# A change to a kernel

A Trainium2 kernel in raw Bass. Each change is traced through the code before it is run; then its result is given, and at the end why.

## The inputs

From the reference program:

~~~python
kernel_name = 'mk_early_fusion_embed_d1_tok_img768_r4_8785c7'
~~~

The reference program's inputs, by name, type and shape:

~~~text
x: float32 [64, 3, 224, 224]
x_txt: int32 [64, 77]
L0_tok_W: float32 [192, 768]
L0_tok_b: float32 [192]
L0_tok_class_token: float32 [192]
L0_tok_pos_emb: float32 [197, 192]
L0_txt_emb: float32 [8000, 192]
L0_txt_Wq: float32 [64, 192]
L0_txt_bq: float32 [192]
L0_txt_Wk: float32 [64, 192]
L0_txt_bk: float32 [192]
L0_txt_Wv: float32 [64, 192]
L0_txt_bv: float32 [192]
L0_txt_Wf: float32 [192, 192]
L0_txt_bf: float32 [192]
L0_txt_g1: float32 [192]
L0_txt_b1: float32 [192]
L0_txt_g2: float32 [192]
L0_txt_b2: float32 [192]
L0_attn_Wq: float32 [192, 256]
L0_attn_Wk: float32 [192, 256]
L0_attn_Wv: float32 [192, 256]
L0_attn_Wo: float32 [256, 192]
L0_attn_Wg: float32 [192, 192]
L0_ffn_ln_w: float32 [192]
L0_ffn_w_router: float32 [192, 16]
L0_ffn_wi: float32 [16, 192, 768]
L0_ffn_wo: float32 [16, 768, 192]
~~~

## The kernel

This version passes the check below. Parts that the changes do not touch are left out, as marked.

~~~python
from contextlib import ExitStack
import numpy as np
import concourse.bass as bass
from concourse import mybir
F32 = mybir.dt.float32
I32 = mybir.dt.int32
BF16 = mybir.dt.bfloat16
ALU = mybir.AluOpType
ACT = mybir.ActivationFunctionType
AX = mybir.AxisListType
ds = bass.ds
BATCH = 64
TXT = 77
IMG = 196
SEQ = 1 + IMG + TXT
D = 192
D0, D1 = 128, 64
# ... lines 18 to 21 left out
HD = D // TH
# ... lines 23 to 25 left out
GATHERS = 4
# ... lines 27 to 30 left out
C_OFF = (0, 99, 197)
C_LEN = (99, 98, 77)
CH = 99
NC_ = 3
PADT = C_OFF[2] + CH
KD = D // 96
AH, AD = 4, 64
DIM = AH * AD
AT0, AT1, AT2 = 0, SEQ, SEQ + (SEQ - C_OFF[1])
ATW = AT2 + C_LEN[2]
EXP = 16
# ... lines 42 to 44 left out
TILES = -(-BATCH * SEQ // TILE) + EXP
# ... lines 46 to 64 left out
class Scope:
    def __init__(self, nc, ctx, prefix):
        self.nc, self.ctx, self.prefix = nc, ctx, prefix
    def sb(self, name, shape, dt=F32):
        return self.ctx.enter_context(self.nc.sbuf_tensor(f"{self.prefix}_{name}", shape, dt))
    def ps(self, name, shape, dt=F32):
        return self.ctx.enter_context(self.nc.psum_tensor(f"{self.prefix}_{name}", shape, dt))
    def sem(self, name):
        return self.ctx.enter_context(self.nc.semaphore(f"{self.prefix}_{name}"))
def text_phase(nc, io, txt, ident, sems):
    with ExitStack() as ctx:
        S = Scope(nc, ctx, "t")
        S.sem = lambda name: sems.sem(f"t_{name}")
# ... lines 78 to 83 left out
        rows = S.sb("rows", [TXT, 2, GATHERS, D])
# ... lines 85 to 87 left out
        wv = S.sb("wv", [128, D])
# ... lines 89 to 151 left out
        def _(sp):
# ... lines 153 to 156 left out
            sp.dma_start(wv[:], io["wv"]).then_inc(loaded, 16)
# ... lines 158 to 163 left out
        def _(pool):
# ... lines 165 to 167 left out
            with pool.Fori(0, BATCH // (2 * GATHERS)) as j:
                for par in range(2):
# ... lines 170 to 174 left out
                    for g in range(GATHERS):
                        pool.indirect_dma_start(
                            out=rows[:, par, g, :], out_offset=None, in_=io["emb"],
                            in_offset=bass.IndirectOffsetOnAxis(ap=ids_now[:, par, g:g + 1], axis=0),
                        ).then_inc(gathered[par], 16)
            def stage(b, par):
                pool.tensor_copy(hqk[:, par, :], h[:, 0, cols(b, 2)])
                pool.tensor_copy(hv[0:SLICE, par, :], h[0:D1, 1, cols(b, 2)]).then_inc(staged, 1)
# ... lines 183 to 190 left out
            def add(b, n, pair, par):
# ... lines 192 to 194 left out
                if par:
                    pool.tensor_tensor(share[0:D1, 2, :], o_sb[0:D1, 2, :], inv[0:D1, 2, :], ALU.mult)
                pool.tensor_tensor(share[:, par, :], o_sb[:, par, :], inv[:, par, :], ALU.mult).then_inc(shared, 1)
                pool.wait_ge(shared, n + 1)
                if par:
                    carry(pool, passed_pool)
                    pool.tensor_tensor(share[0:D1, 3, :], o_sb[D1:128, 2, :], inv[D1:128, 2, :], ALU.mult).then_inc(shifted, 1)
                    pool.wait_ge(shifted, pair)
                carry(pool, passed_pool)
                if par:
                    pool.tensor_tensor(h[0:D1, 1, cols(b - 1)], h[0:D1, 1, cols(b - 1)], share[0:D1, 2, :], ALU.add)
                    pool.tensor_tensor(h[0:D1, 1, cols(b)], h[0:D1, 1, cols(b)], share[0:D1, 3, :], ALU.add)
# ... lines 207 to 218 left out
        def _(act):
# ... lines 220 to 233 left out
            def v_relu(n, slot):
                act.wait_ge(v_projected, n + 2)
                for i in range(2):
                    v4 = ps_q[0:TXT, i * D:(i + 1) * D].rearrange("p (g two d) -> p g two d", two=2, d=HD)
                    to = v_sb[0:TXT, slot + i, :].rearrange("p (g q d) -> p g q d", q=4, d=HD)[:, :, 0:4:3, :]
                    act.activation(to, v4, ACT.Relu).then_inc(v_made, 1)
# ... lines 240 to 243 left out
            def take_o(n, par):
# ... lines 245 to 247 left out
                act.activation(o_sb[:, par:1 + 2 * par, :], o_ps[:, par:1 + 2 * par, :], ACT.Copy).then_inc(o_out, 1)
# ... lines 249 to 259 left out
            for layer in range(LAYERS):
# ... lines 261 to 269 left out
                with act.Fori(0, FSTEPS // 2) as j:
                    for par in range(2):
# ... lines 272 to 275 left out
                        act.activation(tb[0:D1, par, 1, :], h[0:D1, 1, ds(q * FCOL, FCOL)], ACT.Identity,
                                       scale=aff1[0:D1, 0, 1:2], bias=aff1[0:D1, 1, 1:2]).then_inc(t_ready, 1)
            act.wait_ge(aff2_ready, LAYERS + 1)
            with act.Fori(0, FSTEPS // 2) as j:
                for par in range(2):
# ... lines 281 to 284 left out
                    act.activation(tb[0:D1, par, 1, :], h[0:D1, 1, ds(q * FCOL, FCOL)], ACT.Identity,
                                   scale=aff2[0:D1, 0, 1:2], bias=aff2[0:D1, 1, 1:2]).then_inc(y_ready, 1)
        @block.tensor
        def _(pe):
# ... lines 289 to 291 left out
            with pe.Fori(0, BATCH // (2 * GATHERS)) as j:
                for par in range(2):
                    pe.wait_ge(gathered[par], GATHERS * (16 * j + 16))
                    for g in range(GATHERS):
                        pe.wait_ge(embedded, 2 * GATHERS * j + par * GATHERS + g + 1)
                        pe.transpose(ps_s[:, g % 2, 0:TXT], rows[:, par, g, 0:D0], ident[0:TXT, 0:TXT])
                        pe.transpose(ps_s[0:D1, g % 2, TXT:2 * TXT], rows[:, par, g, D0:D], ident[0:TXT, 0:TXT]).then_inc(rows_turned, 1)
            def project(pair, par):
                pe.wait_ge(staged, pair + 1)
                for c in range(3):
                    t = slice(2 * c * TXT, 2 * (c + 1) * TXT)
# ... lines 303 to 305 left out
            def project_v(par):
                for i in range(2):
                    pe.matmul(ps_q[0:TXT, i * D:(i + 1) * D], hv[:, par, i * TXT:(i + 1) * TXT], wv[:],
                              start=True, stop=True).then_inc(v_projected, 1)
            def keep_busy(n):
                for _ in range(n):
                    pe.matmul(ps_pt[:, 0, 0:2 * D], ident[:], wf[:].rearrange("p c d -> p (c d)"), start=True, stop=True)
            def scores(k):
                t = slice((k % 2) * TXT, (k % 2 + 1) * TXT)
                for c in range(3):
                    for r in range(4):
                        g = slice(32 * r, 32 * r + 32)
# ... lines 318 to 320 left out
            def turn_scores(par):
                for c in range(3):
                    for r in range(4):
                        head = 4 * c + r
                        mm = pe.transpose(ps_pt[0:TXT, head // 6, (head % 6) * TXT:(head % 6 + 1) * TXT], lowered[0:TXT, par, r, c, :],
                                          ident[0:TXT, 0:TXT])
                mm.then_inc(turned, 1)
            def mix(k):
                def pairs(slot, which):
                    for out in (o_ps, d_ps):
                        for i in range(2):
                            for q, (b4, g) in enumerate(which):
# ... lines 333 to 372 left out
            for layer in range(LAYERS):
# ... lines 374 to 379 left out
                with pe.Fori(0, FSTEPS // 2) as j:
                    for par in range(2):
                        pe.wait_ge(t_ready, layer * FSTEPS + 2 * j + par + 1)
                        lo, hi = tb[:, par, 0, :], tb[:, par, 1, :]
                        pe.matmul(ps_s[:, par, 0:FCOL], wf[:, 0, 0:D0], lo, start=True, stop=False)
                        pe.matmul(ps_s[:, par, 0:FCOL], wf[:, 1, 0:D0], hi, start=False, stop=True)
                        pe.matmul(ps_s[0:D1, 2 + par, 0:FCOL], wf[:, 0, D0:D], lo, start=True, stop=False)
                        pe.matmul(ps_s[0:D1, 2 + par, 0:FCOL], wf[:, 1, D0:D], hi, start=False, stop=True).then_inc(f_ready, 1)
            with pe.Fori(0, FSTEPS // 2) as j:
                for par in range(2):
                    pe.wait_ge(y_ready, 2 * j + par + 1)
                    for k in range(4):
                        t = slice(k * TXT, (k + 1) * TXT)
                        pe.wait_ge(y_stored, 8 * j + 4 * par + k + 7)
                        pe.transpose(ps_s[0:TXT, k % 2, 0:D0], tb[:, par, 0, t], ident[:])
                        pe.transpose(ps_s[0:TXT, k % 2, D0:D], tb[0:D1, par, 1, t], ident[0:D1, 0:D1]).then_inc(y_turned, 1)
        @block.vector
        def _(dve):
# ... lines 398 to 400 left out
            dve.memset(hv[D1:128, :, :], 0.0)
# ... lines 402 to 420 left out
            with dve.Fori(0, BATCH // 2) as j:
                for par in range(2):
# ... lines 423 to 426 left out
                    dve.scalar_tensor_tensor(out=h[0:D1, 1, cols(b)], in0=ps_s[0:D1, par, TXT:2 * TXT], scalar=2.0,
                                             in1=pos[0:D1, 1, :], op0=ALU.mult, op1=ALU.add).then_inc(embedded, 1)
# ... lines 429 to 431 left out
            def lower(n, par):
# ... lines 433 to 436 left out
                dve.tensor_tensor(lowered[:, par, :, :, :], s, top[:, par, :, :].unsqueeze(3).to_broadcast(wide),
# ... lines 438 to 443 left out
            def measure(quad, n):
                dve.wait_ge(added, n + 1)
                dve.bn_stats(out=stats[:, 0, ds(quad, 1), :], in_=h[:, 0, cols(4 * quad, 4)])
                dve.bn_stats(out=stats[0:D1, 1, ds(quad, 1), :], in_=h[0:D1, 1, cols(4 * quad, 4)]).then_inc(z_ready, 1)
# ... lines 448 to 454 left out
            def affine(aff, count, which, n, ready):
                dve.bn_aggr(out=mv[:, 0, :], in_=stats[:, 0, 0:count, :].rearrange("p n s -> p (n s)"))
                ch.step(dve.bn_aggr(out=mv[0:D1, 1, :], in_=stats[0:D1, 1, 0:count, :].rearrange("p n s -> p (n s)")))
# ... lines 458 to 465 left out
            for layer in range(LAYERS):
                dve.wait_ge(aff2_ready, layer + 1)
                dve.tensor_scalar(h[0:D1, 1, :], h[0:D1, 1, :], aff2[0:D1, 0, 1:2], aff2[0:D1, 1, 1:2],
                                  ALU.mult, ALU.add).then_inc(base_high, 1)
                turns(dve, layer, turn)
                dve.wait_ge(z_ready, (layer + 1) * (BATCH // 4))
                dve.sem_inc(passed_dve, 1)
                affine(aff1, BATCH // 4, 1, 2 * layer + 1, aff1_ready)
                with dve.Fori(0, FSTEPS // 2) as j:
                    for par in range(2):
                        q = 2 * j + par
                        dve.wait_ge(f_ready, layer * FSTEPS + q + 1)
                        dve.scalar_tensor_tensor(out=h[:, 0, ds(q * FCOL, FCOL)], in0=ps_s[:, par, 0:FCOL], scalar=vecs[:, 0, 0:1],
                                                 in1=tb[:, par, 0, :], op0=ALU.add, op1=ALU.add)
                        dve.scalar_tensor_tensor(out=h[0:D1, 1, ds(q * FCOL, FCOL)], in0=ps_s[0:D1, 2 + par, 0:FCOL],
                                                 scalar=vecs[0:D1, 0, 1:2], in1=tb[0:D1, par, 1, :], op0=ALU.add,
                                                 op1=ALU.add).then_inc(u_made, 1)
                        dve.wait_ge(u_made, layer * FSTEPS + q + 3)
                        dve.bn_stats(out=stats[:, 0, ds(q, 1), :], in_=h[:, 0, ds(q * FCOL, FCOL)])
                        dve.bn_stats(out=stats[0:D1, 1, ds(q, 1), :], in_=h[0:D1, 1, ds(q * FCOL, FCOL)]).then_inc(u_ready, 1)
                dve.wait_ge(u_ready, (layer + 1) * FSTEPS)
                dve.sem_inc(passed_dve, 1)
                affine(aff2, FSTEPS, 3, 2 * layer + 2, aff2_ready)
            with dve.Fori(0, BATCH // 2) as j:
                for par in range(2):
                    b = 2 * j + par
                    dve.wait_ge(y_turned, b + 1)
                    dve.tensor_copy(txt[:, ds(b, 1), :], ps_s[0:TXT, par, 0:D]).then_inc(y_stored, 1)
def carry(engine, sem):
    engine.sem_inc(sem, 1)
def fusion_phase(nc, io, out, txt, ident, rows_dram, table_dram, run, sems):
    with ExitStack() as ctx:
        S = Scope(nc, ctx, "f")
        S.sem = lambda name: sems.sem(f"f_{name}")
        xk = S.sb("patches", [128, 2, KP, 2 * CH])
# ... lines 501 to 512 stand in the diff
        ones = S.sb("ones", [CH, CH], BF16)
        rank = S.sb("rank", [CH, NC_, EXP])
        minus_half = S.sb("minus_half", [CH, NC_])
        pad_ids = S.sb("pad_ids", [128, TABLE // 128], I32)
        tid = S.sb("tid", [CH, NC_])
        tid_i = S.sb("tid_i", [CH, 2, NC_], I32)
        h = S.sb("h", [CH, 4, NC_, D])
        st1, st2 = S.sb("st1", [CH, NC_, 6]), S.sb("st2", [CH, NC_, 6])
        mv1, mv2 = S.sb("mv1", [CH, NC_, 2]), S.sb("mv2", [CH, NC_, 2])
        ve1, ve2 = S.sb("ve1", [CH, NC_]), S.sb("ve2", [CH, NC_])
# ... lines 523 to 529 stand in the diff
        va = S.sb("va", [128, 2, NC_, AH, AD + 1])
        th = S.sb("th", [CH, 2, NC_, D])
        at = S.sb("at", [128, AH, ATW])
        den, rden = S.sb("den", [CH, NC_, AH]), S.sb("rden", [CH, NC_, AH])
        o = S.sb("o", [CH, NC_, AH, AD])
        oT = S.sb("oT", [128, 2, PADT])
# ... lines 536 to 542 stand in the diff
        ranked = S.sb("ranked", [CH, NC_, EXP])
        first = S.sb("first", [CH, NC_])
        hot = S.sb("hot", [CH, NC_, EXP], BF16)
        at_cum, at_run = S.sb("at_cum", [CH, NC_, EXP]), S.sb("at_run", [CH, NC_, EXP])
        prio, place, over = (S.sb(n, [CH, NC_]) for n in ("prio", "place", "over"))
        slot0 = S.sb("slot0", [CH, NC_])
        slot = S.sb("slot", [CH, 2, NC_], I32)
        ob = S.sb("ob", [CH, 2, NC_, D])
        B = [S.ps(f"bank{n}", [128, 512]) for n in range(8)]
        loaded, made, filled = S.sem("loaded"), S.sem("made"), S.sem("filled")
        xk_in = [S.sem("xk_in0"), S.sem("xk_in1")]
        rows_out = [S.sem("rows_out0"), S.sem("rows_out1")]
        slots_out = [S.sem("slots_out0"), S.sem("slots_out1")]
        (tok_done, h_ready, text_ready, var1, rstd1, ln1, xT_turned, xT_lo, xT_hi, qk_done, qk_read, fm,
         vg_done, vg_ready, at_done, masked, num_done, o_ready, oT_turned, oT_ready, oT_high, y_done, h2_ready,
         var2, rstd2, rms_ready, l_ready, normed, base_ready, nT_turned, nT_ready, lg_done, ex_in, ex_ready,
         rp_ready, hot_ready, cum_done, slots_ready, ob_ready, pool_chain, chain, passed_dve, passed_pool) = (S.sem(n) for n in (
             "tok_done", "h_ready", "text_ready", "var1", "rstd1", "ln1", "xT_turned", "xT_lo", "xT_hi", "qk_done",
             "qk_read", "fm", "vg_done", "vg_ready", "at_done", "masked", "num_done", "o_ready", "oT_turned", "oT_ready", "oT_high",
             "y_done", "h2_ready", "var2", "rstd2", "rms_ready", "l_ready", "normed", "base_ready", "nT_turned",
             "nT_ready", "lg_done", "ex_in", "ex_ready", "rp_ready", "hot_ready", "cum_done", "slots_ready", "ob_ready",
             "pool_chain", "chain", "passed_dve", "passed_pool"))
        LOADS = 12
        MADE = 14
        def turns(engine, turn):
            for i in range(8):
                turn(i, i % 4, True, i >= 1, i >= 2, i >= 3, i >= 4)
            with engine.Fori(0, BATCH // 4 - 3) as j:
                for k in range(4):
                    turn(4 * j + 8 + k, k, True, True, True, True, True)
            for i in range(BATCH - 4, BATCH + 4):
# ... lines 574 to 576 left out
        rows_v = rows_dram.rearrange("(b t) n -> b t n", t=SEQ)
        @block.sync
        def _(sp):
# ... lines 580 to 582 left out
            for t, n in ((wq, "a_wq"), (wk, "a_wk"), (wv, "a_wv"), (wg, "a_wg")):
                sp.dma_start(t[:], io[n]).then_inc(loaded, 16)
            sp.dma_start(wo[:], io["a_wo"].rearrange("(k p) n -> p k n", p=128)).then_inc(loaded, 16)
            sp.dma_start(wr[:], io["w_router"]).then_inc(loaded, 16)
# ... lines 587 to 591 left out
            def load_patches(b, p2):
                sp.wait_ge(tok_done, b + 1)
                carry(sp, passed_sp)
                sp.dma_start(xk[:, p2, :, :].rearrange("p k t -> p (k t)"),
                             io["patches"][ds(b, 1), :, :].rearrange("b p n -> (b p) n")).then_inc(xk_in[p2], 16)
            def store_rows(b, q):
                sp.wait_ge(ob_ready, b + 1)
                carry(sp, passed_sp)
                for n in range(NC_):
                    rows = slice(0, C_LEN[n])
                    sp.dma_start(rows_v[ds(b, 1), C_OFF[n]:C_OFF[n] + C_LEN[n], :].rearrange("b t n -> (b t) n"),
                                 rt[rows, q, n, :]).then_inc(rows_out[q], 16)
                    sp.dma_start(out[ds(b, 1), C_OFF[n]:C_OFF[n] + C_LEN[n], :].rearrange("b t n -> (b t) n"),
                                 ob[rows, q, n, :]).then_inc(rows_out[q], 16)
# ... lines 606 to 619 left out
        def _(pool):
# ... lines 621 to 623 left out
            for t in (xT, qk, oT, nT, rt, at):
# ... lines 625 to 633 left out
            def turn(i, p4, a, b1, b2, c, d):
                p2 = p4 % 2
# ... lines 636 to 650 left out
                if c:
                    q = 1 - p2
                    pool.wait_ge(normed, i - 2)
                    pool.tensor_tensor(rt[:, q, :, D:2 * D], h[:, (p4 + 1) % 4, :, :], ln2[:], ALU.add).then_inc(base_ready, 1)
                if d:
                    pool.wait_ge(slots_ready, i - 2)
                    carry(pool, passed_pool)
                    for n in range(NC_):
                        rows = slice(0, C_LEN[n])
                        pool.indirect_dma_start(
                            out=table_dram, out_offset=bass.IndirectOffsetOnAxis(ap=slot[rows, p2, n:n + 1], axis=0),
                            in_=tid_i[rows, p2, n:n + 1], in_offset=None,
                            bounds_check=EXP * REGION - 1, oob_is_err=False).then_inc(slots_out[p2], 16)
                if c:
                    q = 1 - p2
# ... lines 666 to 671 left out
                    pool.tensor_tensor(ob[:, q, :, :], ob[:, q, :, :], rt[:, q, :, D:2 * D], ALU.add).then_inc(ob_ready, 1)
            PER = 4
            for i in range(8):
                turn(i, i % 4, True, i >= 1, i >= 2, i >= 3, i >= 4)
            done = ch.n
            with pool.Fori(0, BATCH // 4 - 3) as j:
                for k in range(4):
                    ch.base, ch.n = done + (4 * j + k) * PER, 0
                    turn(4 * j + 8 + k, k, True, True, True, True, True)
                    assert ch.n == PER, ch.n
            ch.base, ch.n = done + (BATCH - 12) * PER, 0
            for i in range(BATCH - 4, BATCH + 4):
                turn(i, i % 4, i < BATCH, i - 1 < BATCH, i - 2 < BATCH, i - 3 < BATCH, True)
            for q in range(2):
                pool.wait_ge(slots_out[q], 16 * NC_ * (BATCH // 2))
        @block.scalar
        def _(act):
            act.wait_ge(made, MADE)
            def turn(i, p4, a, b1, b2, c, d):
                p2 = p4 % 2
                if a:
                    if not isinstance(i, int) or i >= 4:
                        act.wait_ge(l_ready, i - 3)
                        act.wait_ge(base_ready, i - 3)
                    act.activation(h[0:TXT, p4, 2, :], txt[:, ds(i, 1), :].rearrange("p b n -> p (b n)"), ACT.Copy).then_inc(text_ready, 1)
                if b1:
                    q = 1 - p2
                    for n in range(4):
                        act.wait_ge(qk_done, 4 * (i - 1) + n + 1)
                        act.wait_ge(fm, 4 * (i - 1) + n + 1)
                        act.activation(e_sb[:, n, :], B[3 + n][:, 0:SEQ], ACT.Exp)
# ... lines 703 to 710 stand in the diff
                    act.wait_ge(vg_done, 4 * (i - 1) + 2)
                    act.activation(va[0:CH, q, 2, :, 0:AD], B[4][0:CH, 0:DIM].rearrange("p (h e) -> p h e", h=AH), ACT.Copy).then_inc(vg_ready, 1)
                    act.wait_ge(vg_done, 4 * (i - 1) + 3)
                    act.activation(th[:, q, 0:2, :], B[5][0:CH, 0:2 * D].rearrange("p (c n) -> p c n", c=2), ACT.Tanh, scale=0.5).then_inc(vg_ready, 1)
                    act.wait_ge(vg_done, 4 * (i - 1) + 4)
# ... lines 716 to 722 stand in the diff
                if c:
                    act.wait_ge(ex_in, i - 2)
                    act.activation(ex[:], less[:], ACT.Exp).then_inc(ex_ready, 1)
            turns(act, turn)
        @block.tensor
        def _(pe):
            pe.wait_ge(loaded, 16 * LOADS)
            pe.wait_ge(made, MADE)
            pe.sem_inc(tok_done, 2)
            def tokens(i, p2, part):
                if part == 0:
                    pe.wait_ge(h_ready, i + 1)
                    pe.wait_ge(xk_in[p2], 16 * ((i - p2) // 2) + 16 if isinstance(i, int) else 8 * (i - p2) + 16)
                n, runs = ((0, range(0, KP // 2)), (0, range(KP // 2, KP)), (1, range(KP)))[part]
                for k in runs:
                    mm = pe.matmul(B[0][0:CH, n * D:(n + 1) * D], xk[:, p2, k, n * CH:(n + 1) * CH], wt[:, k, :],
                                   start=(k == 0), stop=(k == KP - 1))
# ... lines 740 to 749 stand in the diff
                for g in range(2):
                    for part in range(2):
                        for r in range(2):
                            n = 4 * g + 2 * part + r
                            bank = B[3 + n % 4]
                            if n >= 4:
                                pe.wait_ge(masked, 8 * m + n - 3)
                            elif projected:
                                pe.wait_ge(qk_read, 4 * (m + 1) + n + 1)
                            kh = qk[AD * r:AD * r + AD, p2, 2 + g, :]
                            qh = qk[AD * r:AD * r + AD, p2, g, :]
                            if part == 0:
                                mm = pe.matmul(bank[0:CH, 0:SEQ], kh[:, 0:CH], qh[:, 0:SEQ], start=True, stop=True)
                            else:
                                w1 = SEQ - C_OFF[1]
                                pe.matmul(bank[0:CH, 0:w1], kh[:, C_OFF[1]:C_OFF[1] + CH], qh[:, C_OFF[1]:SEQ], start=True, stop=True)
                                mm = pe.matmul(bank[0:CH, w1:w1 + C_LEN[2]], kh[:, C_OFF[2]:PADT], qh[:, C_OFF[2]:SEQ],
                                               start=True, stop=True)
                            mm.then_inc(at_done, 1)
            def queries_keys(m, p2, attended, finished):
                pe.wait_ge(xT_lo, m + 1)
                pe.wait_ge(xT_hi, m + 1)
                if finished:
# ... lines 773 to 794 stand in the diff
                    pe.wait_ge(vg_ready, 4 * m + 4)
                for n in range(NC_):
                    if projected:
                        pe.wait_ge(vg_ready, 4 * m + 5 + n)
                    for hh in range(AH):
                        for jj in range(n + 1):
                            at0 = (AT0, AT1, AT2)[jj] + C_OFF[n] - C_OFF[jj]
                            mm = pe.matmul(B[3 + n][0:C_LEN[n], hh * (AD + 1):(hh + 1) * (AD + 1)],
                                           at[:, hh, at0:at0 + C_LEN[n]], va[:, p2, jj, hh, :],
                                           start=(jj == 0), stop=(jj == n))
                    mm.then_inc(num_done, 1)
            def counts(m):
                pe.wait_ge(hot_ready, m + 1)
                for n in range(NC_):
                    for jj in range(n + 1):
                        w = tri if jj == n else ones
                        pe.matmul(B[7][0:CH, n * EXP:(n + 1) * EXP], w[0:C_LEN[jj], :], hot[0:C_LEN[jj], jj, :],
                                  start=(jj == 0), stop=(jj == n))
                for jj in range(NC_):
                    mm = pe.matmul(B[7][0:CH, NC_ * EXP:(NC_ + 1) * EXP], ones[0:C_LEN[jj], :], hot[0:C_LEN[jj], jj, :],
                                   start=(jj == 0), stop=(jj == NC_ - 1))
                mm.then_inc(cum_done, 1)
            def turn(i, p4, a, b1, b2, c, d):
                p2 = p4 % 2
                q2 = 1 - p2
                following = not isinstance(i, int) or i + 1 < BATCH
                if isinstance(i, int) and i == 0:
                    tokens(0, 0, 0)
                    tokens(0, 0, 1)
                if a:
                    tokens(i, p2, 2)
                if b1:
                    queries_keys(i - 1, q2, attended=b2, finished=c)
                if b2:
                    if c and not b1:
                        pe.wait_ge(h2_ready, i - 2)
                    attend(i - 2, p2, projected=b1)
# ... lines 832 to 834 left out
                if b1:
                    values_gate(i - 1, q2, attended=b2)
                if b2:
                    numerators(i - 2, p2, projected=b1)
                if c:
                    pe.wait_ge(nT_ready, i - 2)
                    pe.wait_ge(slots_ready, i - 2)
                    for n in range(NC_):
                        for k in range(KD):
                            mm = pe.matmul(B[7][0:CH, n * EXP:(n + 1) * EXP], nT[:, k, C_OFF[n]:C_OFF[n] + CH], wr[:, k, :],
                                           start=(k == 0), stop=(k == KD - 1))
# ... lines 846 to 851 left out
                if b2:
                    pe.wait_ge(o_ready, i - 1)
                    if a:
                        pe.wait_ge(xT_lo, i + 1)
                        pe.wait_ge(xT_hi, i + 1)
                    for k in range(2):
                        for n in range(NC_):
                            mm = pe.transpose(B[1 + k][:, C_OFF[n]:C_OFF[n] + C_LEN[n]],
                                              o[0:C_LEN[n], n, 2 * k:2 * k + 2, :].rearrange("p h e -> p (h e)"),
                                              ident[0:C_LEN[n], 0:C_LEN[n]])
# ... lines 862 to 864 left out
                if b2:
                    pe.wait_ge(oT_ready, i - 1)
                    pe.wait_ge(oT_high, i - 1)
                    for n in range(NC_):
                        bank, col = (B[6], n * D) if n < 2 else (B[3], 0)
                        for k in range(2):
                            mm = pe.matmul(bank[0:CH, col:col + D], oT[:, k, C_OFF[n]:C_OFF[n] + CH], wo[:, k, :],
# ... lines 872 to 877 left out
        def _(dve):
# ... lines 879 to 888 left out
            ch.step(dve.tensor_scalar(tid[:, 2:3], tid[:, 2:3], float(C_OFF[2] - 2 * CH - 0), None, ALU.add))
            ch.settle()
            ch.step(dve.tensor_scalar(tid[:], tid[:], -float(SEQ), None, ALU.add))
            ch.settle()
            def turn(i, p4, a, b1, b2, c, d):
                p2 = p4 % 2
                q2 = 1 - p2
                hc = (p4 + 1) % 4
                def masks(first):
                    for n in range(first, first + 4):
                        hh, part = 2 * (n // 4) + n % 2, (n % 4) // 2
                        dve.wait_ge(at_done, 8 * (i - 2) + n + 1)
                        lo, hi = (AT0, AT1) if part == 0 else (AT1, ATW)
                        dve.tensor_tensor(at[0:CH, hh, lo:hi], B[3 + n % 4][0:CH, 0:hi - lo], mask[:, lo:hi], ALU.mult).then_inc(masked, 1)
# ... lines 903 to 914 left out
                if a:
# ... lines 916 to 918 left out
                    dve.tensor_tensor(h[:, p4, 0:2, :], B[0][0:CH, 0:2 * D].rearrange("p (c n) -> p c n", c=2), posb[:],
# ... lines 920 to 939 left out
                if b1:
                    for n in range(4):
                        dve.wait_ge(qk_read, 4 * (i - 1) + n + 1)
                        dve.scalar_tensor_tensor(out=qk[:, q2, n, 0:SEQ], in0=e_sb[:, n, :], scalar=1.0, in1=r_sb[:, n, :],
# ... lines 944 to 946 left out
                if c:
                    dve.wait_ge(l_ready, i - 2)
                    dve.wait_ge(rms_ready, i - 2)
                    if not isinstance(i, int) or i >= 5:
                        dve.wait_ge(rows_out[q2], 48 * (i - 3 - (1 - p2)) if not isinstance(i, int) else 96 * ((i - 3) // 2))
# ... lines 952 to 957 left out
                if d:
                    wide = [CH, NC_, EXP]
                    cum = B[7][0:CH, 0:NC_ * EXP].rearrange("p (c e) -> p c e", c=NC_)
                    dve.wait_ge(cum_done, i - 3)
                    dve.tensor_tensor(at_cum[:], cum, hot[:], ALU.mult)
                    ch.step(dve.tensor_tensor(at_run[:], hot[:], run[:].unsqueeze(1).to_broadcast(wide), ALU.mult))
                    ch.settle()
                    dve.tensor_reduce(out=prio[:], in_=at_cum[:], axis=AX.X, op=ALU.add)
                    ch.step(dve.tensor_reduce(out=place[:], in_=at_run[:], axis=AX.X, op=ALU.add))
                    ch.step(dve.scalar_tensor_tensor(out=run[:], in0=B[7][0:CH, NC_ * EXP:(NC_ + 1) * EXP], scalar=float(CAP),
                                                     in1=run[:], op0=ALU.min, op1=ALU.add))
                    ch.step(dve.tensor_scalar(tid[:], tid[:], float(SEQ), None, ALU.add))
                    ch.settle()
                    dve.tensor_scalar(over[:], prio[:], CAP + 0.5, float(NO_ROW), ALU.is_gt, ALU.mult)
                    ch.step(dve.tensor_tensor(slot0[:], prio[:], place[:], ALU.add))
                    ch.settle()
                    if not isinstance(i, int) or i >= 6:
                        dve.wait_ge(slots_out[p2], 24 * (i - 4 - p2) if not isinstance(i, int) else 48 * ((i - 4) // 2))
                    dve.tensor_copy(tid_i[:, p2, :], tid[:])
                    dve.tensor_tensor(slot[:, p2, :], slot0[:], over[:], ALU.add).then_inc(slots_ready, 1)
                if a:
                    dve.wait_ge(rstd1, i + 1)
                    if not isinstance(i, int) or i >= 1:
                        dve.wait_ge(xT_turned, i)
                    for n in range(NC_):
                        mm = dve.tensor_scalar(ln[:, n, :], h[:, p4, n, :], mv1[:, n, 0:1], rs1[:, n:n + 1], ALU.subtract, ALU.mult)
                    mm.then_inc(ln1, 1)
                if b2:
                    for n in range(NC_):
                        dve.wait_ge(num_done, 3 * (i - 2) + n + 1)
                        num = B[3 + n][0:C_LEN[n], 0:AH * (AD + 1)].rearrange("p (h e) -> p h e", h=AH)
                        ch.step(dve.tensor_scalar(den[0:C_LEN[n], n, :], num[:, :, AD], 1e-6, None, ALU.max))
                        ch.settle()
                        ch.step(dve.reciprocal(rden[0:C_LEN[n], n, :], den[0:C_LEN[n], n, :]))
                        ch.settle()
                        mm = dve.tensor_tensor(o[0:C_LEN[n], n, :, :], num[:, :, 0:AD],
                                               rden[0:C_LEN[n], n, :].unsqueeze(2).to_broadcast([C_LEN[n], AH, AD]), ALU.mult)
# ... lines 995 to 1001 stand in the diff
                if c:
                    lg = B[7][0:CH, 0:NC_ * EXP].rearrange("p (c e) -> p c e", c=NC_)
                    wide = [CH, NC_, EXP]
                    dve.wait_ge(lg_done, i - 2)
                    ch.step(dve.tensor_reduce(out=best[:], in_=lg, axis=AX.X, op=ALU.max))
                    ch.settle()
                    dve.tensor_tensor(less[:], lg, best[:].unsqueeze(2).to_broadcast(wide), ALU.subtract).then_inc(ex_in, 1)
                    ch.step(dve.tensor_tensor(eq[:], lg, best[:].unsqueeze(2).to_broadcast(wide), ALU.is_equal))
                    ch.settle()
                    ch.step(dve.tensor_tensor(ranked[:], eq[:], rank[:], ALU.mult))
                    ch.settle()
                    ch.step(dve.tensor_reduce(out=first[:], in_=ranked[:], axis=AX.X, op=ALU.max))
                    ch.settle()
                    dve.tensor_tensor(hot[:], rank[:], first[:].unsqueeze(2).to_broadcast(wide), ALU.is_equal).then_inc(hot_ready, 1)
                    dve.wait_ge(ex_ready, i - 2)
                    ch.step(dve.tensor_reduce(out=esum[:], in_=ex[:], axis=AX.X, op=ALU.add))
                    ch.settle()
                    dve.reciprocal(rt[:, q2, :, 2 * D:2 * D + 1].rearrange("p c o -> p (c o)"), esum[:]).then_inc(rp_ready, 1)
                if b2:
                    dve.wait_ge(y_done, i - 1)
                    dve.scalar_tensor_tensor(out=gated[:, 0:2, :], in0=th[:, p2, 0:2, :], scalar=1.0,
                                             in1=B[6][0:CH, 0:2 * D].rearrange("p (c n) -> p c n", c=2), op0=ALU.add, op1=ALU.mult)
                    ch.step(dve.scalar_tensor_tensor(out=gated[:, 2, :], in0=th[:, p2, 2, :], scalar=1.0, in1=B[3][0:CH, 0:D],
                                                     op0=ALU.add, op1=ALU.mult))
                    ch.settle()
                    dve.scalar_tensor_tensor(out=h[:, (p4 + 2) % 4, :, :], in0=gated[:], scalar=0.5, in1=h[:, (p4 + 2) % 4, :, :],
                                             op0=ALU.mult, op1=ALU.add).then_inc(h2_ready, 1)
            PER = 21
            for i in range(8):
                turn(i, i % 4, True, i >= 1, i >= 2, i >= 3, i >= 4)
# ... lines 1032 to 1041 left out
def moe_phase(nc, io, out, ident, rows_dram, table_dram, run, sems):
    with ExitStack() as ctx:
        S = Scope(nc, ctx, "m")
        S.sem = lambda name: sems.sem(f"m_{name}")
# ... lines 1046 to 1063 left out
        g = S.sb("rows", [TILE, NB, ROW])
# ... lines 1065 to 1112 left out
        def _(pool):
            pool.memset(g[:], 0.0).then_inc(made, 1)
            pool.wait_ge(made, 1)
            def gather(t, j, p):
# ... lines 1117 to 1120 left out
                pool.indirect_dma_start(
                    out=g[:, p, :], out_offset=None, in_=rows_dram,
                    in_offset=bass.IndirectOffsetOnAxis(ap=idt[:, p:p + 1], axis=0),
                    bounds_check=BATCH * SEQ - 1, oob_is_err=False).then_inc(rows_in[p], 16)
            def scatter(t, p):
                pool.wait_ge(finished, t + 1)
                carry(pool, passed_pool)
                pool.indirect_dma_start(
                    out=out.rearrange("b t n -> (b t) n"), out_offset=bass.IndirectOffsetOnAxis(ap=idt[:, p:p + 1], axis=0),
                    in_=ob[:, p, :], in_offset=None,
                    bounds_check=BATCH * SEQ - 1, oob_is_err=False).then_inc(rows_out[p], 16)
# ... lines 1132 to 1148 left out
        def _(act):
# ... lines 1150 to 1156 left out
            def x_copy(t):
                act.wait_ge(x_turned, t + 1)
                act.activation(xa[:], ps_x[0][:, 0:TILE], ACT.Copy).then_inc(xa_ready, 1)
# ... lines 1160 to 1179 left out
        def _(pe):
            pe.wait_ge(loaded, 16)
            pe.wait_ge(tiles_ready, 1)
            def turn_x(t, j, p):
                pe.wait_ge(rows_in[p], 16 * j + 16)
                pe.transpose(ps_x[0][:, 0:TILE], g[:, p, 0:D0], ident[:])
                pe.transpose(ps_x[1][0:D1, 0:TILE], g[:, p, D0:D], ident[:]).then_inc(x_turned, 1)
            def up(t, j, w, seen):
# ... lines 1188 to 1192 left out
                for f in range(FC):
                    c = f % HC
                    pe.matmul(ps_u[f // HC][:, c * TILE:(c + 1) * TILE], wi[:, w, f * 128:(f + 1) * 128], xa[:],
                              start=(c == 0), stop=False, skip_group_check=True)
                pe.wait_ge(xr_ready, t + 1)
                for c in range(HC):
                    for half in range(2):
                        rows = slice(D1 * half, D1 * half + D1)
                        mm = pe.matmul(ps_u[half][:, c * TILE:(c + 1) * TILE], wi[rows, w, F + c * 128:F + (c + 1) * 128], xr[rows, :],
                                       start=False, stop=(c == HC - 1), skip_group_check=True)
# ... lines 1203 to 1232 left out
        def _(dve):
# ... lines 1234 to 1243 left out
            ch.step(dve.tensor_tensor(upto[:], below[:], nt[:].unsqueeze(1).to_broadcast([1, EXP, EXP]), ALU.mult))
# ... lines 1245 to 1248 left out
            ch.step(dve.tensor_tensor(past[:], tnum[:].unsqueeze(2).to_broadcast(w), ends[:].unsqueeze(1).to_broadcast(w), ALU.is_ge))
# ... lines 1250 to 1252 left out
            ch.step(dve.tensor_tensor(past[:], past[:], nt[:].unsqueeze(1).to_broadcast(w), ALU.mult))
# ... lines 1254 to 1271 left out
            def x_copy(t):
                dve.wait_ge(x_turned, t + 1)
                dve.tensor_copy(xr[0:D1, :], ps_x[1][0:D1, 0:TILE])
                dve.tensor_copy(xr[D1:128, :], ps_x[1][0:D1, 0:TILE]).then_inc(xr_ready, 1)
# ... lines 1276 to 1299 left out
def build(nc, io, out):
    with ExitStack() as ctx:
        S = Scope(nc, ctx, "g")
        rows_dram = nc.dram_tensor("token_rows", [BATCH * SEQ, ROW], F32, kind="Internal").ap()
        table_dram = nc.dram_tensor("expert_table", [TABLE, 1], I32, kind="Internal").ap()
        ident = S.sb("ident", [128, 128])
        run = S.sb("run", [CH, EXP])
        made = S.sem("made")
        with nc.Block() as block:
            @block.gpsimd
            def _(pool):
                pool.memset(ident[:], 0.0).then_inc(made, 1)
                pool.wait_ge(made, 1)
                pool.affine_select(out=ident[:], in_=ident[:], compare_op=ALU.not_equal, fill=1.0, base=0,
                                   pattern=[[-1, 128]], channel_multiplier=1).then_inc(made, 1)
                pool.wait_ge(made, 2)
        with ExitStack() as texts:
            txt = Scope(nc, texts, "g").sb("txt", [TXT, BATCH, D])
            text_phase(nc, io, txt, ident, S)
            fusion_phase(nc, io, out, txt, ident, rows_dram, table_dram, run, S)
        moe_phase(nc, io, out, ident, rows_dram, table_dram, run, S)
def layout(inputs):
    a = {k: np.asarray(v) for k, v in inputs.items()}
    f = np.float32
    r = {}
    r["ids"] = np.ascontiguousarray(a["x_txt"].T)
    r["emb"] = a["L0_txt_emb"]
    p, i = np.meshgrid(np.arange(TXT), np.arange(D // 2))
    pe = np.zeros((TXT, D), f)
    pe[:, ::2] = np.sin(p / 2500 ** (2 * i / D)).T
    pe[:, 1::2] = np.cos(p / 2500 ** (2 * i / D)).T
    pos = np.zeros((128, 2, TXT), f)
    pos[:, 0] = pe.T[0:D0]
    pos[0:D1, 1] = pe.T[D0:D]
    r["pos"] = pos
    wqk = np.zeros((2, SLICE, 3, 4, 32), f)
    qk_bias = np.zeros((4, 32, 2, 3), f)
    for s, n in enumerate("qk"):
        wqk[s, :, :, :, 0:HD] = a[f"L0_txt_W{n}"].reshape(SLICE, 3, 4, HD)
        qk_bias[:, 0:HD, s, :] = a[f"L0_txt_b{n}"].reshape(3, 4, HD).transpose(1, 2, 0)
    r["wqk"] = wqk.reshape(128, 3, 128)
    r["qk_bias"] = qk_bias.reshape(128, 2, 3)
    r["wv"] = np.zeros((128, D), f)
    r["wv"][0:SLICE], r["wv"][SLICE] = a["L0_txt_Wv"], a["L0_txt_bv"]
    r["Wf"] = np.zeros((128, 2, D), f)
    r["Wf"][:, 0], r["Wf"][0:D1, 1] = a["L0_txt_Wf"][0:D0], a["L0_txt_Wf"][D0:D]
    vecs = np.zeros((128, 5, 2), f)
    for n, name in enumerate(("bf", "g1", "b1", "g2", "b2")):
        vecs[:, n, 0] = a[f"L0_txt_{name}"][0:D0]
        vecs[0:D1, n, 1] = a[f"L0_txt_{name}"][D0:D]
    r["vecs"] = vecs
    r["ones"] = np.ones((1, 2 * TXT), f)
    G, P = 14, 16
    x = a["x"].reshape(BATCH, 3, G, P, G, P).transpose(0, 1, 3, 5, 2, 4).reshape(BATCH, KP, 128, IMG)
    patches = np.zeros((BATCH, 128, KP, 2 * CH), f)
    patches[:, :, :, 1:1 + IMG] = x.transpose(0, 2, 1, 3)
    r["patches"] = patches.reshape(BATCH, 128, KP * 2 * CH)
    r["w_tok"] = a["L0_tok_W"].T.reshape(KP, 128, D).transpose(1, 0, 2)
    pe = np.zeros((2 * CH, D), f)
    pe[0:1 + IMG] = a["L0_tok_pos_emb"]
    r["pos_emb"] = pe.reshape(2, CH, D).transpose(1, 0, 2)
    tb = np.zeros((2 * CH, D), f)
    tb[0] = a["L0_tok_class_token"]
    tb[1:1 + IMG] = a["L0_tok_b"]
# ... lines 1364 to 1371 stand in the diff
    r["mask"] = np.concatenate([(t[:, o:] >= s + o) & (s < n) for o, n in zip(C_OFF, C_LEN)], axis=1).astype(f)
    r["rank"] = np.broadcast_to(np.arange(EXP, 0, -1, dtype=f), (CH, NC_, EXP))
    r["below"] = np.tril(np.ones((EXP, EXP), f))[None]
    r["tnum"] = np.arange(TILES, dtype=f)[None]
    wi, wo = a["L0_ffn_wi"], a["L0_ffn_wo"]
    tail = wi[:, D0:D].reshape(EXP, D1, 2, F // 2).transpose(0, 2, 1, 3).reshape(EXP, 128, F // 2)
    r["wi"] = np.concatenate([wi[:, 0:D0], tail], axis=2)
    r["wo"] = wo.reshape(EXP, FC, 128, D).transpose(2, 0, 1, 3)
    return {k: np.ascontiguousarray(v) for k, v in r.items()}
def kernel(**inputs):
    from concourse import bacc
    from concourse.bass_utils import run_bass_kernel_spmd as run
    nc = bacc.Bacc("TRN2", target_bir_lowering=False, num_devices=1)
    arrays = layout(inputs)
    io = {k: nc.dram_tensor(f"in_{k}", v.shape, mybir.dt.from_np(v.dtype), kind="ExternalInput").ap()
          for k, v in arrays.items()}
    out = nc.dram_tensor("out", [BATCH, SEQ, D], F32, kind="ExternalOutput").ap()
    build(nc, io, out)
    r = run(nc, [{f"in_{k}": v for k, v in arrays.items()}], core_ids=[0])
    return r.results[0]["out"]
~~~

## The check

Each version is built for the chip and then run in the instruction-level simulator with its race detector on. The run must end, and the outputs must be finite and agree with the reference within bounds. A version can fail by a data race, a semaphore race, a deadlock, NaN or inf, wrong values, a read of memory that it has not written, or a refusal by the build. The simulator fills memory that was never written with NaN and refuses most reads of bytes that still belong to an earlier tile. The race detector takes semaphore waits and drains, with what follows from them, as order. Queue order serves between TensorE's matmuls and transposes, except in the row-tile case below; on another engine it does not order a compute instruction's write after an earlier compute instruction's read, whatever the distance. It also counts as data races, when nothing orders them, two engines on one PSUM bank and 32-partition quadrant, reads included; two matmuls from different row tiles of one tiling mode into one bank and quadrant; and two Pool instructions in which different Q7 cores both read or both write the same 16 partitions, the cores being counted from each operand's start partition. A wait on an engine's compute instruction covers its earlier compute instructions. Most reads of SBUF or PSUM bytes last written under another tensor's name are refused, padding included.

## Change 1, to the kernel above

~~~diff
--- before.py
+++ after.py
@@ -501,12 +501,12 @@
         wt = S.sb("w_tok", [128, KP, D])
         posb = S.sb("pos_bias", [CH, 2, D])
         bias = S.sb("bias", [CH, 2, D])
-        wq = S.sb("wq", [128, KD, DIM])
-        wk = S.sb("wk", [128, KD, DIM])
-        wv = S.sb("wv", [128, KD, DIM])
-        wg = S.sb("wg", [128, KD, D])
+        wq = S.sb("wq", [128, 2, DIM])
+        wk = S.sb("wk", [128, 2, DIM])
+        wv = S.sb("wv", [128, 2, DIM])
+        wg = S.sb("wg", [128, 2, D])
         wo = S.sb("wo", [128, DIM // 128, D])
-        wr = S.sb("wr", [128, KD, EXP])
+        wr = S.sb("wr", [128, 2, EXP])
         lnw = S.sb("lnw", [CH, D])
         mask = S.sb("mask", [CH, ATW])
         tri = S.sb("tri", [CH, CH], BF16)
@@ -523,7 +523,7 @@
         rs1, rs2, rms = S.sb("rs1", [CH, NC_]), S.sb("rs2", [CH, NC_]), S.sb("rms", [CH, NC_])
         ms1, ms2, ms3 = (S.sb(n, [CH, NC_]) for n in ("ms1", "ms2", "ms3"))
         ln = S.sb("ln", [CH, NC_, D])
-        xT = S.sb("xT", [128, 2, KD, PADT])
+        xT = S.sb("xT", [128, 2, 2, PADT])
         e_sb = S.sb("e", [128, 4, SEQ])
         r_sb = S.sb("r", [128, 4, SEQ])
         qk = S.sb("qk", [128, 2, 4, PADT])
@@ -536,7 +536,7 @@
         gated = S.sb("gated", [CH, NC_, D])
         ln2 = S.sb("ln2", [CH, NC_, D])
         rt = S.sb("rt", [CH, 2, NC_, ROW])
-        nT = S.sb("nT", [128, KD, PADT])
+        nT = S.sb("nT", [128, 2, PADT])
         best = S.sb("best", [CH, NC_])
         eq, less, ex = (S.sb(n, [CH, NC_, EXP]) for n in ("eq", "less", "ex"))
         esum = S.sb("esum", [CH, NC_])
@@ -703,8 +703,8 @@
                         act.activation(r_sb[:, n, :], B[3 + n][:, 0:SEQ], ACT.Relu).then_inc(qk_read, 1)
                 if c:
                     act.wait_ge(nT_turned, i - 2)
-                    act.activation(nT[0:96, 0, 0:SEQ], B[1][0:96, 0:SEQ], ACT.Copy)
-                    act.activation(nT[0:96, 1, 0:SEQ], B[2][0:96, 0:SEQ], ACT.Copy).then_inc(nT_ready, 1)
+                    act.activation(nT[:, 0, 0:SEQ], B[1][:, 0:SEQ], ACT.Copy)
+                    act.activation(nT[:, 1, 0:SEQ], B[2][:, 0:SEQ], ACT.Copy).then_inc(nT_ready, 1)
                 if b1:
                     act.wait_ge(vg_done, 4 * (i - 1) + 1)
                     act.activation(va[0:CH, q, 0:2, :, 0:AD], B[3][0:CH, :].rearrange("p (c h e) -> p c h e", c=2, h=AH), ACT.Copy).then_inc(vg_ready, 1)
@@ -716,7 +716,7 @@
                     act.activation(th[:, q, 2, :], B[6][0:CH, 0:D], ACT.Tanh, scale=0.5).then_inc(vg_ready, 1)
                 if a:
                     act.wait_ge(xT_turned, i + 1)
-                    act.activation(xT[0:96, p2, 0, 0:SEQ], B[1][0:96, 0:SEQ], ACT.Copy).then_inc(xT_lo, 1)
+                    act.activation(xT[:, p2, 0, 0:SEQ], B[1][:, 0:SEQ], ACT.Copy).then_inc(xT_lo, 1)
                 if b2:
                     act.wait_ge(oT_turned, i - 1)
                     act.activation(oT[:, 0, 0:SEQ], B[1][:, 0:SEQ], ACT.Copy).then_inc(oT_ready, 1)
@@ -740,10 +740,10 @@
                 if part == 2:
                     mm.then_inc(tok_done, 1)
             def turned(source):
-                for k in range(KD):
-                    for n in range(NC_):
-                        mm = pe.transpose(B[1 + k][0:96, C_OFF[n]:C_OFF[n] + C_LEN[n]],
-                                          source[0:C_LEN[n], n, 96 * k:96 * k + 96], ident[0:C_LEN[n], 0:C_LEN[n]])
+                for n in range(NC_):
+                    rows, to = slice(0, C_LEN[n]), slice(C_OFF[n], C_OFF[n] + C_LEN[n])
+                    pe.transpose(B[1][:, to], source[rows, n, 0:D0], ident[rows, rows])
+                    mm = pe.transpose(B[2][:, to], source[rows, n, D0:D].unsqueeze(1).to_broadcast([C_LEN[n], 2, D1]), ident[rows, rows])
                 return mm
             def attend(m, p2, projected):
                 pe.wait_ge(fm, 4 * m + 8)
@@ -773,22 +773,35 @@
                     pe.wait_ge(h2_ready, m - 1)
                 elif attended:
                     pe.wait_ge(vg_ready, 4 * m)
-                for n, (w, c) in enumerate(((wq, 0), (wq, 1), (wk, 0), (wk, 1))):
-                    for k in range(KD):
-                        mm = pe.matmul(B[3 + n][:, 0:SEQ], w[:, k, 128 * c:128 * c + 128], xT[:, p2, k, 0:SEQ],
-                                       start=(k == 0), stop=(k == KD - 1))
-                    mm.then_inc(qk_done, 1)
+                for w, first in ((wq, 0), (wk, 2)):
+                    for c in range(2):
+                        pe.matmul(B[3 + first + c][:, 0:SEQ], w[:, 0, 128 * c:128 * c + 128], xT[:, p2, 0, 0:SEQ],
+                                  start=True, stop=False, skip_group_check=True)
+                    for c in range(2):
+                        rows = slice(D1 * c, D1 * c + D1)
+                        pe.matmul(B[3 + first + c][:, 0:SEQ], w[rows, 1, 128 * c:128 * c + 128], xT[rows, p2, 1, 0:SEQ],
+                                  start=False, stop=True, skip_group_check=True).then_inc(qk_done, 1)
             def values_gate(m, p2, attended):
-                for n, (w, width, chunks) in enumerate(((wv, DIM, (0, 1)), (wv, DIM, (2,)), (wg, D, (0, 1)), (wg, D, (2,)))):
-                    if attended:
-                        pe.wait_ge(masked, 8 * (m - 1) + n + 5)
-                    else:
-                        pe.wait_ge(qk_read, 4 * m + n + 1)
-                    for c, cc in enumerate(chunks):
-                        for k in range(KD):
-                            mm = pe.matmul(B[3 + n][0:CH, c * width:(c + 1) * width], xT[:, p2, k, C_OFF[cc]:C_OFF[cc] + CH], w[:, k, :],
-                                           start=(k == 0), stop=(k == KD - 1))
-                    mm.then_inc(vg_done, 1)
+                parts = [(0, 0, wv, DIM, 0), (0, DIM, wv, DIM, 1), (1, 0, wv, DIM, 2), (2, 0, wg, D, 0), (2, D, wg, D, 1), (3, 0, wg, D, 2)]
+                def part(j, level, rows, start):
+                    bank, col, w, width, cc = parts[j]
+                    return pe.matmul(B[3 + bank][0:CH, col:col + width], xT[rows, p2, level, C_OFF[cc]:C_OFF[cc] + CH], w[rows, level, :],
+                                     start=start, stop=(level == 1), skip_group_check=True)
+                for j in range(6):
+                    bank, col = parts[j][0:2]
+                    if col == 0:
+                        if attended:
+                            pe.wait_ge(masked, 8 * (m - 1) + bank + 5)
+                        else:
+                            pe.wait_ge(qk_read, 4 * m + bank + 1)
+                    part(j, 0, slice(0, 128), col == 0)
+                low, high = slice(0, D1), slice(D1, 128)
+                part(0, 1, low, False)
+                part(2, 1, high, False)
+                part(1, 1, low, False).then_inc(vg_done, 2)
+                part(3, 1, high, False)
+                part(4, 1, low, False).then_inc(vg_done, 1)
+                part(5, 1, high, False).then_inc(vg_done, 1)
             def numerators(m, p2, projected):
                 pe.wait_ge(masked, 8 * m + 8)
                 if not projected:
@@ -995,7 +1008,7 @@
                     mm.then_inc(o_ready, 1)
                 if a:
                     dve.wait_ge(xT_turned, i + 1)
-                    dve.tensor_copy(xT[0:96, p2, 1, 0:SEQ], B[2][0:96, 0:SEQ]).then_inc(xT_hi, 1)
+                    dve.tensor_copy(xT[:, p2, 1, 0:SEQ], B[2][:, 0:SEQ]).then_inc(xT_hi, 1)
                 if b2:
                     dve.wait_ge(oT_turned, i - 1)
                     dve.tensor_copy(oT[:, 1, 0:SEQ], B[2][:, 0:SEQ]).then_inc(oT_high, 1)
@@ -1364,8 +1377,10 @@
     r["tok_bias"] = tb.reshape(2, CH, D).transpose(1, 0, 2)
     for n, w in (("a_wq", "L0_attn_Wq"), ("a_wk", "L0_attn_Wk"), ("a_wv", "L0_attn_Wv"), ("a_wg", "L0_attn_Wg"),
                  ("w_router", "L0_ffn_w_router")):
-        r[n] = np.zeros((128, KD, a[w].shape[1]), f)
-        r[n][0:96] = a[w].reshape(KD, 96, -1).transpose(1, 0, 2)
+        r[n] = np.zeros((128, 2, a[w].shape[1]), f)
+        r[n][:, 0], r[n][0:D1, 1] = a[w][0:D0], a[w][D0:D]
+        if n != "w_router":
+            r[n][D1:128, 1] = a[w][D0:D]
     r["a_wo"] = a["L0_attn_Wo"]
     r["ln_w"] = a["L0_ffn_ln_w"]
     s, t = np.arange(CH)[:, None], np.arange(SEQ)[None, :]
~~~

### Trace

1. The hunks in order.
- Weights `wq, wk, wv, wg, wr`, and `xT`, `nT`: the size `KD` becomes 2.
- ACT copies of `nT` and `xT` level 0: 96 partitions become 128, from B[1] and B[2].
- `turned`: per chunk, one transpose of columns 0:128 into B[1] and one of columns 128:192, broadcast twice, into B[2].
- `queries_keys`: banks 3 to 6 get a full-row matmul plus a 64-row one; `qk_done` is touched.
- `values_gate`: six parts over banks 3 to 6, level 1 on row halves; `vg_done` is touched, once by 2.
- DVE copy of `xT` level 1: 128 partitions from B[2].
- `layout`: rows split as 128 + 64, with the 64 duplicated at rows 64:128 for all but the router.

2. Sizes. `KD = D // 96` is 192 // 96 = 2, so each buffer keeps its bytes. `r[n]` has shape (128, 2, cols), equal to the SBUF tiles loaded by `sp.dma_start(t[:], io[n])`. No growth, and the loads still number the same.

3. Do the transposes fill what is read? The widest `to` ends at 197 + 77 = 274 = SEQ, 1096 bytes, inside a bank. B[1] gets 128 output partitions from `source[rows, n, 0:D0]`. B[2] gets 2 x 64 = 128 from the step-0 broadcast, so partitions 0:64 and 64:128 carry features 128 to 191 twice. `ident[rows, rows]` is square with 99, 98 or 77 rows. The zero step is a free-dimension step of an SBUF operand; the partition dimension remains dim 0, as the Trainium skill on SBUF requires. Whether the builder accepts the three-dimensional operand in a transpose is not shown, which leaves a small risk of refusal.

4. Does the wider copy meet padding or a newly shared quadrant? Columns 274 to 295 of `xT` and `nT` are read by 99-wide slices from 197. `for t in (xT, qk, oT, nT, rt, at):` on Pool names both tensors; its body is left out. The copies now write partitions 96:127 too, which that loop may already have cleared. Partitions 96:127 of B[1] and B[2] were formerly written only by the `o` transposes. Those come after `pe.wait_ge(xT_lo, i + 1)` and `pe.wait_ge(xT_hi, i + 1)`, so the wider copies are finished.

5. Is the router value right? Its matmuls keep `nT[:, k, ...]` against `wr[:, k, :]` on all 128 rows. Level 1 of `nT` holds duplicates in rows 64:128, but `wr` is zero there because of `if n != "w_router"`. Finite duplicates times zero add nothing.

6. `queries_keys`, by hand. For wq: B[3] full with start, B[4] full with start; then rows 0:64 add to B[3] and rows 64:128 add to B[4]. For wk: B[5] with low rows, B[6] with high rows. Each level-1 product uses 64 features once, and the duplicated weight supplies rows 64:128. Could two row tiles meet in a bank? Banks 3 and 5 see only low, banks 4 and 6 only high. The full-array matmuls use a different tiling mode. `attend` uses `bank = B[3 + n % 4]` with r = n % 2, so it also has low on 3 and 5, high on 4 and 6. `qk_done` rises by four per image: 1, 2, 3, 4 for m = 0, the same as ACT's `4 * (i - 1) + n + 1`. No crossing here.

7. `values_gate`, full parts. j=0 starts B[3] at column 0, j=1 adds columns 256:512 without start; j=2 starts B[4]; j=3 starts B[5] at 0, j=4 takes columns 192:384 without start; j=5 starts B[6]. The Trainium skill on PSUM says a first matmul clears the bits over the whole bank on the quadrants written, and a later one without the flag overwrites where the bit is clear. M is 99, four quadrants every time, so j=1 and j=4 overwrite properly. The level-1 parts then accumulate. Arithmetic holds on queue order.

8. `vg_done` counts, for m = 0: part 1 gives 2, part 4 gives 3, part 5 gives 4. For a middle m = 20 they give 82, 83, 84, and for m = 63, 254, 255, 256. ACT waits `4 * (i - 1) + 1` for B[3], +2 for B[4], +3 for B[5], +4 for B[6]. Part 2, which finishes B[4], is issued before part 1, and the Trainium skill on TensorE states that matmuls complete in program order, so the value 2 covers B[4]. The bank waits `masked, 8 * (m - 1) + bank + 5` and `qk_read, 4 * m + bank + 1` precede each bank's first write, as before.

9. Which row tile adds to which bank in the level-1 tail?
- `part(0, 1, low, False)`: B[3], rows 0:64.
- `part(2, 1, high, False)`: B[4], rows 64:128.
- `part(1, 1, low, False)`: B[3], rows 0:64.
- `part(3, 1, high, False)`: B[5], columns 0:192, rows 64:128.
- `part(4, 1, low, False)`: B[5], columns 192:384, rows 0:64.
- `part(5, 1, high, False)`: B[6], rows 64:128.
B[3] is consistently low. B[5] is not: tuple 3 is `(2, 0, wg, D, 0)` and tuple 4 is `(2, D, wg, D, 1)`, both bank index 2.

10. Is that pair separated? The two calls stand on adjacent lines with no `pe.wait_ge` or drain between them. Both have K = 64 and M = 99, hence the same tiling mode with row tiles starting at 0 and 64. Both outputs are partitions 0:99 of B[5], touching all four quadrants. Disjoint columns do not help: the Trainium skill on PSUM says two writes from different row tiles of one mode into one bank and quadrant raise the collision, and that software must order them. The check excludes row tiles from TensorE queue order. In-order completion does not stop the two streams overlapping.

11. When is it met? At i = 1, `b1` is true and `values_gate(0, ...)` runs both lines; it repeats for all 64 images. No schedule inserts an order between them. In the earlier code every `xT` operand spanned all 128 rows, so no such pair existed there.

12. Remaining place: the DVE copy `xT[:, p2, 1, 0:SEQ]` reads B[2] after `dve.wait_ge(xT_turned, i + 1)`, attached to the last transpose, so all 128 partitions are written. Its increment `xT_hi` is waited on at the head of `queries_keys`. That closes.

13. Weighing. Layout, counts and accumulation bits appear sound; a refusal of the broadcast transpose or of the increment by 2 is a minor possibility with no printed support. The high/low pair into B[5] is certain on every schedule and occurs for the first image. The forecast is a PSUM bank conflict between row tiles, reported as a data race.

Verdict before the run: it fails with a data race (chance of passing: 5 in 100).

### Result

The version was refused by the build.

~~~text
AssertionError: matmul: the stationary operand (lhsT) lowers to [[576, 99], [0, 2], [1, 64]], which must be a [K, M] pattern with exactly one free dimension (got 3 dims including the partition dim); slice or rearrange lhsT so its free dims merge (the compiler back end: "RHS AP can only have one free dimension")
  line 889, in _: turns(pe, turn)
  line 569, in turns: turn(i, i % 4, True, i >= 1, i >= 2, i >= 3, i >= 4)
  line 862, in turn: turned(ln).then_inc(xT_turned, 1)
  line 746, in turned: mm = pe.transpose(B[2][:, to], source[rows, n, D0:D].unsqueeze(1).to_broadcast([C_LEN[n], 2, D1]), ident[rows, rows])
~~~

## Trying a fix

The build refuses the second transpose in `turned`, reached through `turned(ln).then_inc(xT_turned, 1)`. `source[rows, n, D0:D].unsqueeze(1).to_broadcast([C_LEN[n], 2, D1])` lowers to `[[576, 99], [0, 2], [1, 64]]`: a row step of NC_ x D = 3 x 192 over 99 partitions, then two free dimensions. Steps 0 and 1 cannot merge into one. The change introduced this operand to put features 128 to 191 on both halves of B[2]. This repair keeps both copies with one free dimension each. Two transposes do so, onto partitions 0:64 and 64:128, with `mm` last, and the full-height copies stay. The trace's steps 9 and 10 found a second fault: B[5] takes a high part and a low part. `part(3, ...)` becomes low, matching part 4.

~~~diff
--- before.py
+++ after.py
@@ -744,5 +744,6 @@
                     rows, to = slice(0, C_LEN[n]), slice(C_OFF[n], C_OFF[n] + C_LEN[n])
                     pe.transpose(B[1][:, to], source[rows, n, 0:D0], ident[rows, rows])
-                    mm = pe.transpose(B[2][:, to], source[rows, n, D0:D].unsqueeze(1).to_broadcast([C_LEN[n], 2, D1]), ident[rows, rows])
+                    pe.transpose(B[2][0:D1, to], source[rows, n, D0:D], ident[rows, rows])
+                    mm = pe.transpose(B[2][D1:128, to], source[rows, n, D0:D], ident[rows, rows])
                 return mm
             def attend(m, p2, projected):
@@ -800,5 +801,5 @@
                 part(2, 1, high, False)
                 part(1, 1, low, False).then_inc(vg_done, 2)
-                part(3, 1, high, False)
+                part(3, 1, low, False)
                 part(4, 1, low, False).then_inc(vg_done, 1)
                 part(5, 1, high, False).then_inc(vg_done, 1)
~~~

Each stationary operand is now a plain [K, 64] pattern. The 99, 98 or 77 input rows exceed 64, so both transposes use row tile 0 and differ only in column tile. The last one carries the increment. Banks 3 and 5 then take only low parts, banks 4 and 6 only high ones, with counts unchanged. Remaining risks are the output starting at partition 64, the increment by 2, and the left-out clearing of padding; passing is likelier than not. Chance of passing: 79 in 100.

The patched version was refused by the build.

~~~text
DOES NOT COMPILE: (Matmult: I-4922)Source Kernel "kernel:"File "kernel.py",line 747 [INTERNAL_ERROR] [NCC_IBIR151] PSUM partition on transpose matrix multiplication outputs must be 0, got partition 64 instead!
[cut]
~~~

### A second try, on top of the first

The operand refusal is gone, but the first patch fell short: it moved one transpose's output to `B[2][D1:128, to]`. The message names line 747 and says a transpose's PSUM output partition must be 0, not 64. D1 is 64, so that output can never be legal. What this try keeps is features 128 to 191 on both halves of B[2], from outputs that start at partition 0. Columns D1:D, 64 to 191, are 128 contiguous features: transposed whole, they put 128 to 191 on partitions 64:128 and 64 to 127 below. A second transpose of D0:D then overwrites partitions 0:64. It must come last and return `mm`, so that `xT_turned` and `nT_turned` cover both. The copies stay unchanged.

~~~diff
--- before.py
+++ after.py
@@ -744,6 +744,6 @@
                     rows, to = slice(0, C_LEN[n]), slice(C_OFF[n], C_OFF[n] + C_LEN[n])
                     pe.transpose(B[1][:, to], source[rows, n, 0:D0], ident[rows, rows])
-                    pe.transpose(B[2][0:D1, to], source[rows, n, D0:D], ident[rows, rows])
-                    mm = pe.transpose(B[2][D1:128, to], source[rows, n, D0:D], ident[rows, rows])
+                    pe.transpose(B[2][:, to], source[rows, n, D1:D], ident[rows, rows])
+                    mm = pe.transpose(B[2][0:D1, to], source[rows, n, D0:D], ident[rows, rows])
                 return mm
             def attend(m, p2, projected):
~~~

Both outputs start at partition 0 and both operands have one free dimension. The two writes overlap on partitions 0:64, but both use row tile 0, so TensorE queue order places the D0:D transpose last, and a transpose overwrites. No wait or count changes. What remains is the increment by 2, the padding that left-out lines clear, and any later fault the build has hidden; passing is likely. Chance of passing: 86 in 100.

The patched version passed the check.

The run confirms that the build accepts two plain transposes starting at partition 0 and that the checked outputs agree; the patched version was not run on a chip. The patch cures the refusal and keeps both copies in B[2]. It gives up the row-tile alternation of parts 1, 3 and 4, now all low, and writes partitions 0:64 twice. The `part(3, ...)` hunk was not tested alone, so its need is not proven by a run.

## Why change 1 failed

The Trainium skill on TensorE gives a transpose as `in.T @ identity`, so the data stands as the stationary operand. The first message states the deciding rule: such an operand has exactly one free dimension. Before the change, `source[0:C_LEN[n], n, 96 * k:96 * k + 96]` was one contiguous run per row.

The second message adds a rule for the output, that a transpose's PSUM output starts at partition 0. The earlier code kept it by writing `B[1 + k][0:96, ...]`.

The trace in hindsight. Step 3 looked at the right operand, as "the step-0 broadcast", and went wrong at its end. It checked that the zero step was not in dim 0, then left "Whether the builder accepts the three-dimensional operand in a transpose is not shown" as a small risk. Dim 0 being sound does not settle how many free dimensions a stationary operand may have. The `o` transpose flattens its operand with `"p h e -> p (h e)"`, which was a printed hint. Step 13 then called a refusal "a minor possibility" and forecast a data race.

The B[5] pair of steps 9 to 11 fits the check's row-tile rule, but no program with that pair was built, so no run showed it. The refusal had to come first. The patched version does not have the pair: `part(3, 1, low, False)` and `part(4, 1, low, False)` both use low rows on B[5]. Step 13's other doubt, the increment by 2, is settled by the last run, which passed with it.

To carry over. When a change puts a broadcast into a matmul's or transpose's stationary operand, write out its step and count pairs and check that the free dimensions merge into one. Check also that a float32 TensorE transpose, like those here, has a PSUM output that starts at partition 0. A build refusal ranks before any race found in the same version.
